# A change to a kernel

A Trainium2 kernel in raw Bass for eight cores. Each change is traced through the code before it is run; then its result is given, and at the end why.

## The inputs

From the reference program:

~~~python
kernel_name = 'mk_seq_postln_d1_jaxref_1024_e19dae'
def setup_inputs(seed: int = 0):
    np.random.seed(seed)
    _w = jnp.asarray
    def _L0_attn_setup():
        import jax, jax.numpy as jnp
        import numpy as np
        B, T, D, H = (4, 8192, 1024, 16)
        EPS = 1e-05
        key = jax.random.key(seed)
        ks = jax.random.split(key, 10)
        s = 1.0 / np.sqrt(D)
        return {'x': jax.random.normal(ks[0], (B, T, D), jnp.float32), 'Wq': jax.random.normal(ks[1], (D, D), jnp.float32) * s, 'bq': jax.random.normal(ks[2], (D,), jnp.float32) * 0.01, 'Wk': jax.random.normal(ks[3], (D, D), jnp.float32) * s, 'bk': jax.random.normal(ks[4], (D,), jnp.float32) * 0.01, 'Wv': jax.random.normal(ks[5], (D, D), jnp.float32) * s, 'bv': jax.random.normal(ks[6], (D,), jnp.float32) * 0.01, 'Wh': jax.random.normal(ks[7], (D, D), jnp.float32) * s, 'bh': jax.random.normal(ks[8], (D,), jnp.float32) * 0.01, 'gamma': jnp.ones((D,), jnp.float32), 'beta': jnp.zeros((D,), jnp.float32)}
    _L0_attn_in = _L0_attn_setup()
    def _L0_ffn_setup():
        import jax, jax.numpy as jnp
        import numpy as np
        EPS = 1e-05
        def _quantize(W):
            gamma = jnp.mean(jnp.abs(W))
            return jnp.clip(jnp.round(W / (gamma + EPS)), -1.0, 1.0)
        key = jax.random.key(seed)
        k_x, k_w1, k_b1, k_w2, k_b2 = jax.random.split(key, 5)
        n_embd = 1024
        d_ff = 4 * n_embd
        B, S = (4, 4096)
        bound1 = 1.0 / np.sqrt(n_embd)
        bound2 = 1.0 / np.sqrt(d_ff)
        x = jax.random.normal(k_x, (B, S, n_embd), dtype=jnp.float32)
        W1 = jax.random.uniform(k_w1, (d_ff, n_embd), jnp.float32, -bound1, bound1)
        b1 = jax.random.uniform(k_b1, (d_ff,), jnp.float32, -bound1, bound1)
        W2 = jax.random.uniform(k_w2, (n_embd, d_ff), jnp.float32, -bound2, bound2)
        b2 = jax.random.uniform(k_b2, (n_embd,), jnp.float32, -bound2, bound2)
        return {'x': x, 'W1': W1, 'b1': b1, 'W2': W2, 'b2': b2}
    _L0_ffn_in = _L0_ffn_setup()
    _d = {
        "L0_attn_x": _L0_attn_in["x"],
        "L0_attn_Wq": _L0_attn_in["Wq"],
        "L0_attn_bq": _L0_attn_in["bq"],
        "L0_attn_Wk": _L0_attn_in["Wk"],
        "L0_attn_bk": _L0_attn_in["bk"],
        "L0_attn_Wv": _L0_attn_in["Wv"],
        "L0_attn_bv": _L0_attn_in["bv"],
        "L0_attn_Wh": _L0_attn_in["Wh"],
        "L0_attn_bh": _L0_attn_in["bh"],
        "L0_attn_gamma": _L0_attn_in["gamma"],
        "L0_attn_beta": _L0_attn_in["beta"],
        "L0_ffn_W1": _L0_ffn_in["W1"],
        "L0_ffn_b1": _L0_ffn_in["b1"],
        "L0_ffn_W2": _L0_ffn_in["W2"],
        "L0_ffn_b2": _L0_ffn_in["b2"],
    }
    _x0 = _d["L0_attn_x"]
    _d["L0_attn_x"] = jax.random.normal(jax.random.fold_in(jax.random.key(seed), 1), (32, 2048, 1024), dtype=_x0.dtype)
    del _x0
    return _d
~~~

## The kernel

This version passes the check below. Parts that the changes do not touch are left out, as marked.

~~~python
import contextlib
import numpy as np
import concourse.bass as bass
import concourse.mybir as mybir
from concourse.bass_utils import run_bass_kernel_spmd
F32 = mybir.dt.float32
BF16 = mybir.dt.bfloat16
F16 = mybir.dt.float16
F8 = mybir.dt.float8e4
AF = mybir.ActivationFunctionType
ALU = mybir.AluOpType
AX = mybir.AxisListType
P = 128
# ... lines 14 to 18 left out
FCN = FF // P
EPS = 1e-5
NG = 16
XS = 256.0
# ... lines 23 to 27 left out
def build_nc(B, T):
    TPB = T // P
    NT = B * TPB
    NP = NT // 2
    PPB = TPB // 2
    NSUP = NT // 4
    GPP = 2 * FCN // NP
    assert T % 512 == 0 and 2 * FCN == GPP * NP
    nc = bass.Bass("TRN2", target_bir_lowering=False)
    x_d = nc.dram_tensor("x", [B, T, D], F32, kind="ExternalInput").ap()
# ... lines 38 to 44 left out
    out_d = nc.dram_tensor("out", [B, T, D], F32, kind="ExternalOutput").ap()
    x2_d = nc.dram_tensor("x2scr", [B, T, D], F32, kind="Internal").ap()
    aform_d = nc.dram_tensor("aform", [NP, P, XFW], F16, kind="Internal").ap()
    xform_d = nc.dram_tensor("xform", [NT // 2, P, XFW], F16, kind="Internal").ap()
    a_d = nc.dram_tensor("ascr", [B, P, 2048], BF16, kind="Internal").ap()
# ... lines 50 to 57 left out
    with contextlib.ExitStack() as es:
        def place(at, tensors):
            made = []
            for name, shape, dt, size in tensors:
                made.append(nc.alloc_sbuf_tensor_at(name, [P] + shape, dt, offset=at))
                at += (size + 63) // 64 * 64
            assert at <= nc.sbuf_usable_end, at - nc.sbuf_usable_end
            return made, at
        base = (nc.sbuf_base + 63) // 64 * 64
        (id32, ones32, ones16, b1c, sm, st_r, st_b, st_e, bnst, mv, gcol, bt, gc, m6, m6r, sel), base = place(
            base, [
# ... lines 69 to 72 left out
                ("bt", [DC, 2], F32, 64), ("gc", [DC], F32, 32), ("m6", [6], F32, 24), ("m6r", [6], F32, 24),
                ("sel", [8], F32, 32)])
        (WF, aXT, BROW, HR, KB0, KB1, KB2, VB0, VB1, VB2, aT), abase = place(base, [
            ("WF", [2, 7, 2, 4, 512], BF16, 114688), ("aXT", [56, P], F16, 14336), ("BROW", [2, 1024], BF16, 4096),
            ("HR", [1024], BF16, 2048)] + [(f"KB{i}", [1024], F32, 4096) for i in range(3)]
            + [(f"VB{i}", [1024], F32, 4096) for i in range(3)] + [("aT", [512], F32, 2048)])
        KB, VB = (KB0, KB1, KB2), (VB0, VB1, VB2)
        (aSTG, XA, XB, EK0, EK1, V160, V161, AST, GW), _ = place(abase, [
            ("aSTG", [14, 512], F16, 14336), ("XA", [1024], F32, 4096), ("XB", [1024], F32, 4096),
            ("EK0", [2048], BF16, 4096), ("EK1", [2048], BF16, 4096), ("V160", [2048], BF16, 4096),
# ... lines 83 to 89 stand in the diff
            + [(f"XR{i}", [1024], F32, 4096) for i in range(4)] + [("hc16", [6, NT], BF16, 12 * NT)])
        A_sb, Q16, QT, XR = (A0, A1), (Q160, Q161), (QT0, QT1), (XR0, XR1, XR2, XR3)
        (BR,), _ = place(abase - 2048 - 4096 * 4, [("BR", [1024], F32, 4096)])
        (R16,), _ = place(abase - 2048 - 4096, [("R16", [2, 1024], BF16, 4096)])
        (W1F, W2Q, HST, RING, XT, STG, XN0, XN1, RES0, RES1, SNAP, HC, T1B, b2b), _ = place(base, [
            ("W1F", [7, 4, 2048], F8, 57344), ("W2Q", [FCN, 1024], F8, 32768),
            ("HST", [NG, 2, 2, 256], BF16, 32768), ("RING", [NR, 2, 2, 256], BF16, NR * 2048),
# ... lines 97 to 101 left out
        XN, RES = (XN0, XN1), (RES0, RES1)
        qbase = base + 57344 + 32768
        (QL0, QL1, QL2, QL3, QLT, QA21), _ = place(qbase, [
# ... lines 105 to 107 left out
        def sem(name):
            return es.enter_context(nc.semaphore(name))
        P_K = es.enter_context(nc.psum_tensor("P_K", [P, 1024], F32))
        P_V = es.enter_context(nc.psum_tensor("P_V", [P, 1024], F32))
        P_A = es.enter_context(nc.psum_tensor("P_A", [P, 512], F32))
        P_SP = es.enter_context(nc.psum_tensor("P_SP", [P, 512], F32))
        P_T = es.enter_context(nc.psum_tensor("P_T", [P, 1024], F32))
# ... lines 115 to 117 left out
        P_O = (P_K, P_V)
        X_P, Y_P, Z_P = (P_A, P_SP), P_T[:, 0:512], P_T[:, 512:1024]
        d_c0, d_c1, d_c2, d_b1 = sem("d_c0"), sem("d_c1"), sem("d_c2"), sem("d_b1")
        d_xa, d_xb, d_gw, d_br = sem("d_xa"), sem("d_xb"), sem("d_gw"), sem("d_br")
        d_wl = (sem("d_wl0"), sem("d_wl1"))
        d_aform, d_axt = sem("d_aform"), (sem("d_axt0"), sem("d_axt1"), sem("d_axt2"))
        d_ast, d_ald = sem("d_ast"), (sem("d_ald0"), sem("d_ald1"))
        d_xr = (sem("d_xr0"), sem("d_xr1"), sem("d_xr2"), sem("d_xr3"))
        d_qst, d_qt = (sem("d_qst0"), sem("d_qst1")), (sem("d_qt0"), sem("d_qt1"))
        d_x2st = (sem("d_x2st0"), sem("d_x2st1"), sem("d_x2st2"), sem("d_x2st3"))
        d_out = (sem("d_out0"), sem("d_out1"))
        v_const, pe_br, v_brow = sem("v_const"), sem("pe_br"), sem("v_brow")
        s_ws, v_wcomb, s_whi, v_wf = sem("s_ws"), sem("v_wcomb"), sem("s_whi"), sem("v_wf")
        v_var, s_std, v_stat, s_xh = sem("v_var"), sem("s_std"), sem("v_stat"), sem("s_xh")
        v_acomb, s_ahi, v_alo = sem("v_acomb"), sem("s_ahi"), sem("v_alo")
        pe_2, pe_5, pe_7 = ((sem("pe_2a"), sem("pe_2b")), (sem("pe_5a"), sem("pe_5b")), (sem("pe_7a"), sem("pe_7b")))
        pe_3, pe_4 = (sem("pe_3a"), sem("pe_3b")), (sem("pe_4a"), sem("pe_4b"))
        pe_1, pe_6 = (sem("pe_1a"), sem("pe_1b")), (sem("pe_6a"), sem("pe_6b"))
        s_n1, s_n2, s_n3 = ((sem("s_n1a"), sem("s_n1b")), (sem("s_n2a"), sem("s_n2b")), (sem("s_n3a"), sem("s_n3b")))
        v_q11, v_q22 = (sem("v_q11a"), sem("v_q11b")), (sem("v_q22a"), sem("v_q22b"))
        v_q12, s_c21 = (sem("v_q12a"), sem("v_q12b")), (sem("s_c21a"), sem("s_c21b"))
        v_sub, s_exp, s_ehi, v_elo = sem("v_sub"), sem("s_exp"), sem("s_ehi"), sem("v_elo")
        v_vp, s_vhi, v_vlo, pe_a, v_asb = sem("v_vp"), sem("s_vhi"), sem("v_vlo"), sem("pe_a"), sem("v_asb")
        v_qn, pe_y, v_z0, v_zy = sem("v_qn"), sem("pe_y"), sem("v_z0"), sem("v_zy")
        v_var2, s_std2, v_fin, s_x2 = sem("v_var2"), sem("s_std2"), sem("v_fin"), sem("s_x2")
        s_gabs, v_gs, v_hc = sem("s_gabs"), sem("v_gs"), sem("v_hc")
        pe_gt, v_q, d_b2 = sem("pe_gt"), sem("v_q"), sem("d_b2")
        d_q = (sem("d_q0"), sem("d_q1"), sem("d_q2"), sem("d_q3"))
        d_xn, d_form, d_xt = (sem("d_xn0"), sem("d_xn1")), sem("d_form"), (sem("d_xt0"), sem("d_xt1"))
        v_comb, s_fhi, v_flo = sem("v_comb"), sem("s_fhi"), sem("v_flo")
        pe_p1, pe_p2, pe_p6, pe_p5, pe_p7, pe_p3, pe_p4 = (sem("pe_p1"), sem("pe_p2"), sem("pe_p6"), sem("pe_p5"),
                                                           sem("pe_p7"), sem("pe_p3"), sem("pe_p4"))
# ... lines 150 to 156 stand in the diff
        def c_sum(u): return sm[:, 48 + 16 * u:64 + 16 * u]
        def c_rcp(u): return sm[:, 80 + 16 * u:96 + 16 * u]
        GT0 = 112
        c128 = sm[:, 144:146]
        negc = sm[:, 146:148]
        epsc = sm[:, 151:152]
        SEL = ((sel[0:2, 0:1], sel[0:2, 1:2]), (sel[0:6, 2:3], sel[0:6, 3:4]))
# ... lines 164 to 171 left out
        F_P1, F_P2, F_P3, F_P4, F_P5, F_P6, F_P7 = range(7)
        FORMS = (F_P5, F_P1, F_P6, F_P7, F_P3, F_P2, F_P4)
        FPOS = {F_P1: 0, F_P2: 1, F_P6: 2, F_P5: 3, F_P7: 4, F_P3: 5, F_P4: 6}
        XGRP = ((0, 2), (2, 5), (5, 7))
        def tile_of(s, hi, sub):
            return 4 * s + 2 * sub + hi
# ... lines 178 to 184 left out
        def sync_program(sp):
            sp.dma_start(out=id32[:], in_=ident_d).then_inc(d_c0, 16)
            sp.dma_start(out=gc[:, :], in_=w_d["gamma"].rearrange("(c p) -> p c", p=P),
# ... lines 188 to 195 left out
            def aforms_in(n, grp):
# ... lines 197 to 199 left out
                if n >= 1:
                    sp.wait_ge((pe_2, pe_7, pe_3)[grp][1], n)
# ... lines 202 to 244 left out
            def forms_in(s):
                for u in range(2):
                    sp.wait_ge(d_form, 16 * (2 * s + u + 1))
                    if u == 0 and s >= 1:
                        sp.wait_ge(pe_p4, NG * s)
# ... lines 250 to 254 left out
            for s in range(NSUP):
                if s + 1 < NSUP:
                    tokens_in(2 * s + 2)
                forms_in(s)
                if s + 1 < NSUP:
                    forms_out(2 * s + 2)
                    tokens_in(2 * s + 3)
                    forms_out(2 * s + 3)
        def gpsimd_program(g):
            def x_in(q):
                if q >= 1:
                    g.wait_ge(v_alo, 7 * q)
                g.dma_start(out=XA[:, :], in_=rows(x_d, 2 * q)).then_inc(d_xa, 16)
                g.dma_start(out=XB[:, :], in_=rows(x_d, 2 * q + 1)).then_inc(d_xb, 16)
# ... lines 269 to 275 stand in the diff
            def bias_in(w):
                if w >= 1:
                    g.wait_ge(pe_br, 4 * w)
                g.dma_start(out=BR[0:1, :], in_=w_d[BIAS[w]].unsqueeze(0)).then_inc(d_br, 16)
            x_in(0)
            bias_in(0)
            for i in range(8):
                w_in(i)
                if i == 5:
                    bias_in(1)
# ... lines 286 to 304 stand in the diff
            for i in range(8, 16):
                w_in(i)
                if i == 13:
                    bias_in(3)
            def a_in(b):
                if b >= 2:
                    g.wait_ge(pe_y, TPB * (b - 1))
                g.dma_start(out=A_sb[b % 2][:, :, :].rearrange("p a b -> p (a b)"),
                            in_=a_d[b]).then_inc(d_ald[b % 2], 16)
# ... lines 314 to 317 left out
            g.wait_ge(d_ast, 16 * B)
            for b in range(min(2, B)):
                a_in(b)
            for p in range(NP + 2):
                if p >= 2 and (p - 2) % PPB == 0 and p - 2 >= PPB and (p - 2) // PPB + 1 < B:
                    a_in((p - 2) // PPB + 1)
                if 1 <= p <= NP:
                    for u in range(2):
# ... lines 326 to 331 stand in the diff
                if p >= 2:
                    x2_out(p - 2, 0)
                if 1 <= p <= NP:
                    for u in range(2):
                        g.wait_ge(v_elo, 2 * (NP + p - 1) + u + 1)
                        g.dma_start(out=q_d[2 * (p - 1) + u], in_=Q16[u][:, :]).then_inc(d_qst[u], 16)
# ... lines 338 to 341 left out
            for e in range(NT):
                s, hi, sub = e // 4, (e // 2) % 2, e % 2
                if e >= 2:
                    g.wait_ge(d_out[e % 2], 16 * (e // 2))
                g.dma_start(out=RES[e % 2][:, :], in_=rows(x2_d, tile_of(s, hi, sub))).then_inc(d_res[e % 2], 16)
                g.wait_ge(d_res[e % 2], 16 * (e // 2 + 1))
                g.tensor_tensor(out=RES[e % 2][:, :], in0=RES[e % 2][:, :], in1=b2b[:, :],
                                op=ALU.add).then_inc(g_b2, 1)
                if e >= 1:
                    s1, hi1, sub1 = (e - 1) // 4, ((e - 1) // 2) % 2, (e - 1) % 2
                    g.wait_ge(v_o, e)
                    g.dma_start(out=rows(out_d, tile_of(s1, hi1, sub1)),
                                in_=RES[(e - 1) % 2][:, :]).then_inc(d_out[(e - 1) % 2], 16)
            g.wait_ge(v_o, NT)
            g.dma_start(out=rows(out_d, NT - 1), in_=RES[(NT - 1) % 2][:, :]).then_inc(d_out[(NT - 1) % 2], 16)
            g.wait_ge(d_out[0], 16 * (NT // 2))
            g.wait_ge(d_out[1], 16 * (NT // 2))
        def vector_program(v):
# ... lines 360 to 362 left out
            v.memset(AST[:], 0.0)
# ... lines 364 to 400 left out
            def aforms(q):
# ... lines 402 to 416 left out
                aform_lo(q, 5, F_P6, xal)
                v.drain()
                aform_lo(q, 6, F_P3, xah)
            def wform_lo(i, k, f, src):
                v.wait_ge(s_whi, 7 * i + k + 1)
                s, kc = (i // 4) % 2, i % 4
# ... lines 423 to 434 stand in the diff
                wform_lo(i, 0, F_P7, aT[:, :])
                v.drain()
                wform_lo(i, 1, F_P5, b12)
                wform_lo(i, 2, F_P1, b11)
                v.drain()
                v.tensor_tensor(out=b11, in0=b22, in1=b12, op=ALU.subtract).then_inc(v_wcomb, 1)
# ... lines 441 to 443 left out
                wform_lo(i, 4, F_P3, b22)
# ... lines 445 to 448 left out
            def bias_rows(w):
                rows_, out = ((2, BROW[0:2, w % 2, :]) if w < 3 else (6, HR[0:6, :]))
                sel_hi, sel_lo = SEL[0 if w < 3 else 1]
                v.wait_ge(pe_br, 4 * (w + 1))
# ... lines 453 to 470 left out
            def c12(s, n):
                dst = buf((KB, VB)[s], n, 1)[:, 512:1024]
                v.wait_ge(s_n2[s], n + 1)
                v.wait_ge(pe_3[s], n + 1)
# ... lines 475 to 499 left out
            def sm_elo(n, u):
                v.wait_ge(s_ehi, 2 * n + u + 1)
                v.tensor_tensor(out=EK[u][:, 1024:2048], in0=buf(KB, n, u)[:, :], in1=EK[u][:, 0:1024],
                                op=ALU.subtract).then_inc(v_elo, 1)
            def sm_vlo(n, u):
                v.wait_ge(s_vhi, 2 * n + u + 1)
                v.tensor_tensor(out=V16[u][:, 1024:2048], in0=buf(VB, n, u)[:, :], in1=V16[u][:, 0:1024],
                                op=ALU.subtract).then_inc(v_vlo, 1)
            def copy_A(b):
                v.wait_ge(pe_a, (b + 1) * TPB)
                if b >= 1:
                    v.wait_ge(d_ast, 16 * b)
                for lo in range(2):
                    for e in range(2):
                        hp = e * 64
                        src = P_T[hp:hp + 64, 0:512].rearrange("p (c w) -> p c w", w=64)
                        dst = [AST[hp:hp + 64, i, :].rearrange("p (c w) -> p c w", w=128)[:, :, hp:hp + 64]
# ... lines 517 to 519 left out
                        else:
                            ins = v.scalar_tensor_tensor(out=dst[1], in0=src, scalar=1.0 / XS, in1=dst[0],
                                                         op0=ALU.mult, op1=ALU.subtract)
                    v.drain()
                ins.then_inc(v_asb, 1)
# ... lines 525 to 537 left out
            for p in range(NP + 1):
                live, prev, ahead = p < NP, p >= 1, p + 2 < NP
                if p >= 2 and (p - 1) % PPB == 0:
                    copy_A((p - 1) // PPB - 1)
# ... lines 542 to 576 left out
            copy_A(B - 1)
# ... lines 578 to 601 left out
            def sm_qlo(p, u):
# ... lines 603 to 608 left out
                v.engine_nop().then_inc(v_elo, 1)
# ... lines 610 to 673 left out
            for w in range(2):
                ins = v.reduce_sum(out=sm[:, GT0 + w:GT0 + w + 1], in_=gcol[:, w * FCN:(w + 1) * FCN], axis=AX.X)
            ins.then_inc(v_gs, 1)
# ... lines 677 to 690 left out
            for k in range(4):
                a11, a12, a22 = W1F[:, F_P1, k, :], W1F[:, F_P2, k, :], W1F[:, F_P4, k, :]
                s4, s1, s2, s3 = W1F[:, F_P3, k, :], W1F[:, F_P5, k, :], W1F[:, F_P6, k, :], W1F[:, F_P7, k, :]
# ... lines 694 to 704 left out
            for n in range(16, 32):
                c = 2 * (n - 16)
                ternary(n, 1, W2Q[:, c:c + 2, :].rearrange("p c d -> p (c d)"))
            v.drain()
            xa, xb = XN0, XN1
            def form_src(f):
                return {F_P5: T1B[:, :], F_P1: xa[:, 0:512], F_P6: xa[:, 0:512], F_P7: xb[:, 0:512],
                        F_P3: xb[:, 512:1024], F_P2: xa[:, 512:1024], F_P4: xa[:, 512:1024]}[f]
# ... lines 713 to 734 left out
            def make_form(n, k):
                if k >= 1:
                    form_lo(n, k - 1)
                elif n >= 1:
                    v.wait_ge(d_form, 16 * n)
                if k < 7:
                    combine(n, k)
# ... lines 742 to 748 stand in the diff
                if hi == 0 and sub == 1:
                    v.wait_ge(pe_ring, NG * (s + 1))
                else:
                    v.wait_ge(pe_end, 3 * s + 1 + hi * (1 + sub))
                v.tensor_tensor(out=r[:, :], in0=r[:, :], in1=P_O[sub][:, :], op=ALU.add).then_inc(v_r2, 1)
                v.drain()
                for q in range(2):
# ... lines 756 to 761 stand in the diff
                v.scalar_tensor_tensor(out=mv[:, e % 2, 4:5], in0=mv[:, e % 2, 0:1], scalar=-1.0,
                                       in1=mv[:, e % 2, 3:4], op0=ALU.mult, op1=ALU.mult)
                v.drain()
                v.tensor_scalar(out=r[:, :], in0=r[:, :], scalar1=mv[:, e % 2, 3:4], scalar2=mv[:, e % 2, 4:5],
                                op0=ALU.mult, op1=ALU.add).then_inc(v_o, 1)
            for s in range(NSUP):
                for g in range(NG):
                    n = s * NG + g
                    hc = HC[:, n % 2, :, :]
                    v.wait_ge(pe_p2, n + 1)
                    v.wait_ge(s_1, n + 1)
                    v.tensor_tensor(out=hc[:, 0, :], in0=Y_P[:, 0:256], in1=SNAP[:, 0, :],
# ... lines 774 to 779 stand in the diff
                                    op=ALU.add).then_inc(v_c22, 1)
                    v.wait_ge(pe_p3, n + 1)
                    v.tensor_tensor(out=hc[:, 1, :], in0=Z_P[:, 0:256], in1=SNAP[:, 1, :],
                                    op=ALU.add).then_inc(v_c12, 1)
                    ring = RING[:, n % NR, :, :, :]
                    v.wait_ge(s_h22, n + 1)
                    v.wait_ge(s_h21, n + 1)
                    v.wait_ge(s_h1, n + 1)
                    if n >= NR:
                        v.wait_ge(pe_ring, n - NR + 1)
                    v.tensor_copy(out=ring[:, 0, :, :], in_=hc[:, 0:4:2, :])
                    v.drain()
# ... lines 792 to 804 stand in the diff
                a.activation(out=mv[:, :, 2], in_=mv[:, :, 1], func=AF.Sqrt, bias=epsc, scale=1.0).then_inc(s_std, 1)
            def xhat(q):
                a.wait_ge(v_stat, q + 1)
                a.activation(out=XA[:, :], in_=XA[:, :], func=AF.Identity, bias=st_b[:, 2 * q:2 * q + 1],
                             scale=st_r[:, 2 * q:2 * q + 1])
                a.activation(out=XB[:, :], in_=XB[:, :], func=AF.Identity, bias=st_b[:, 2 * q + 1:2 * q + 2],
                             scale=st_r[:, 2 * q + 1:2 * q + 2]).then_inc(s_xh, 1)
            def aform_hi(q, ks):
                xal, xah, xbl, xbh = XA[:, 0:512], XA[:, 512:1024], XB[:, 0:512], XB[:, 512:1024]
                for k in ks:
                    f, src, sums = ((F_P5, aT[:, :], 1), (F_P1, xal, 1), (F_P7, xbl, 2), (F_P2, xah, 2),
                                    (F_P4, xbh, 2), (F_P6, xal, 3), (F_P3, xah, 4))[k]
                    a.wait_ge(v_acomb, 4 * q + sums)
# ... lines 818 to 837 stand in the diff
                elif n < NP:
                    a.wait_ge(v_vlo, 2 * n + u + 1)
                else:
                    a.wait_ge(v_z0, 2 * (n - NP) + u + 1)
            def keep1(s, n):
                a.wait_ge(pe_1[s], n + 1)
                if n >= 2:
                    taken(s, n - 2, 1)
                a.copy(out=buf((KB, VB)[s], n, 1)[:, 0:512], in_=BX[s]).then_inc(s_n1[s], 1)
            def keep2(s, n):
                a.wait_ge(pe_6[s], n + 1)
                a.copy(out=buf((KB, VB)[s], n, 1)[:, 512:1024], in_=BX[s]).then_inc(s_n2[s], 1)
            def keep3(s, n):
# ... lines 851 to 853 left out
                a.copy(out=(KB, VB)[s][2][:, 512:1024], in_=BX[s]).then_inc(s_n3[s], 1)
            def c21(s, n):
                a.wait_ge(pe_4[s], n + 1)
                a.copy(out=(KB, VB)[s][2][:, 0:512], in_=BX[s]).then_inc(s_c21[s], 1)
            def exp(n, u):
                kb = buf(KB, n, u)
                a.wait_ge(v_sub, 2 * n + u + 1)
                a.activation(out=kb[:, :], in_=kb[:, :], func=AF.Exp, scale=1.0 / XS).then_inc(s_exp, 1)
                a.drain()
            def ek_hi(n, u):
                if n >= 1:
                    a.wait_ge(pe_a, 2 * (n - 1) + u + 1)
                a.copy(out=EK[u][:, 0:1024], in_=buf(KB, n, u)[:, :]).then_inc(s_ehi, 1)
            def v_hi(n, u):
                a.wait_ge(v_vp, 2 * n + u + 1)
                a.copy(out=V16[u][:, 0:1024], in_=buf(VB, n, u)[:, :]).then_inc(s_vhi, 1)
            def gabs(t):
                a.wait_ge(d_gw, 16 * (t + 1))
                a.activation(out=GW[:, :], in_=GW[:, :], func=AF.Abs, accum_out=gcol[:, t:t + 1]).then_inc(s_gabs, 1)
            a.wait_ge(v_const, 1)
            a.wait_ge(d_c1, 16)
# ... lines 875 to 891 stand in the diff
                if live:
                    keep1(1, p)
                if prev:
                    ek_hi(p - 1, 0)
                if live:
                    keep2(0, p)
                if prev:
                    v_hi(p - 1, 0)
                if ahead:
# ... lines 901 to 906 stand in the diff
                    keep3(0, p)
                if ahead:
                    xhat(p + 2)
                if live:
                    keep3(1, p)
                if prev:
# ... lines 913 to 916 left out
                if ahead:
                    aform_hi(p + 2, range(3))
                if live:
                    c21(1, p)
                if ahead:
                    aform_hi(p + 2, range(3, 7))
# ... lines 923 to 930 stand in the diff
                    a.wait_ge(d_qst[u], 16 * p)
                a.copy(out=Q16[u][:, 0:1024], in_=buf(KB, NP + p, u)[:, :]).then_inc(s_ehi, 1)
            def sqrt2(p, u):
                t = tile_no(p, u)
                a.wait_ge(v_var2, 2 * p + u + 1)
                a.activation(out=mv[:, u, 2:3], in_=mv[:, u, 1:2], func=AF.Sqrt, bias=st_e[:, t:t + 1],
                             scale=1.0).then_inc(s_std2, 1)
            def x2(p, u):
                m = 2 * p + u
                a.wait_ge(v_fin, m + 1)
                a.activation(out=XR[m % 4][:, :], in_=XR[m % 4][:, :], func=AF.Identity, bias=mv[:, u, 4:5],
                             scale=mv[:, u, 3:4]).then_inc(s_x2, 1)
# ... lines 943 to 975 left out
            def form_hi(n, k):
                f = FORMS[k]
                src = {F_P5: T1B[:, :], F_P1: XN0[:, 0:512], F_P6: XN0[:, 0:512], F_P7: XN1[:, 0:512],
                       F_P3: XN1[:, 512:1024], F_P2: XN0[:, 512:1024], F_P4: XN0[:, 512:1024]}[f]
# ... lines 980 to 982 left out
                a.activation(out=STG[:, 2 * f, :], in_=src, func=AF.Copy, scale=XS).then_inc(s_fhi, 1)
            def sqrt3(e):
                a.wait_ge(v_var3, e + 1)
                a.activation(out=mv[:, e % 2, 2:3], in_=mv[:, e % 2, 1:2], func=AF.Sqrt, bias=epsc,
                             scale=1.0).then_inc(s_std3, 1)
# ... lines 988 to 991 left out
            for s in range(NSUP):
                for g in range(NG):
                    n = s * NG + g
# ... lines 995 to 997 left out
                    if n >= 1:
                        a.wait_ge(v_c11, n)
                    a.copy(out=SNAP[:, 0, :], in_=xp[:, 0:256]).then_inc(s_1, 1)
                    a.wait_ge(pe_p6, n + 1)
                    if n >= 1:
                        a.wait_ge(v_c12, n)
# ... lines 1004 to 1009 stand in the diff
                    a.activation(out=hc[:, 3, :], in_=hc[:, 3, :], func=AF.Relu, bias=b1c[:, NG + g:NG + g + 1],
                                 scale=1.0 / XS).then_inc(s_h22, 1)
                    a.wait_ge(pe_p4, n + 1)
                    if n >= 2:
                        a.wait_ge(v_ring, n - 1)
                    a.activation(out=hc[:, 2, :], in_=xp[:, 0:256], func=AF.Relu, bias=b1c[:, NG + g:NG + g + 1],
                                 scale=1.0 / XS).then_inc(s_h21, 1)
# ... lines 1017 to 1023 stand in the diff
                w, kc = i // 4, i % 4
                m = 2 if w < 3 else 6
                pe.wait_ge(d_wl[i % 2], 32 * (i // 2 + 1))
                if kc == 0 and w >= 1:
                    pe.wait_ge(v_brow, w)
                    if w == 2:
                        pe.wait_ge(v_asb, B)
                for c in range(2):
                    for nh in range(2):
                        ins = pe.matmul(out=P_T[0:m, nh * 512:(nh + 1) * 512],
                                        lhsT=bt[:, kc + 4 * c, :] if w < 3 else m6[:, :],
                                        rhs=WL[i % 2][:, c, nh * 512:(nh + 1) * 512],
                                        start=kc == 0 and c == 0, stop=False, skip_group_check=True)
                if kc == 3:
                    pe.wait_ge(d_br, 16 * (w + 1))
                    for nh in range(2):
                        ins = pe.matmul(out=P_T[0:m, nh * 512:(nh + 1) * 512],
                                        lhsT=ones32[0:1, 0:2] if w < 3 else m6r[0:1, :],
                                        rhs=BR[0:1, nh * 512:(nh + 1) * 512], start=False, stop=True,
                                        skip_group_check=True)
                ins.then_inc(pe_br, 1)
            def bias(s, half, bank, start):
                pe.matmul(out=bank, lhsT=ones16[0:2, 0:128], rhs=BROW[0:2, s, half * 512:(half + 1) * 512],
                          start=start, stop=False, skip_group_check=True)
            def product(s, f, bank, start, stop):
                for kc in range(4):
                    for xp, wp in ((0, 0), (1, 0), (0, 1)):
                        ins = pe.matmul(out=bank, lhsT=aXT[:, (2 * FPOS[f] + xp) * 4 + kc, :],
                                        rhs=WF[:, s, f, wp, kc, :], start=start and kc == 0 and (xp, wp) == (0, 0),
                                        stop=stop and kc == 3 and wp == 1, skip_group_check=True)
                return ins
            def outer_A(p, u):
                m = 2 * p + u
                first, last = p % PPB == 0 and u == 0, p % PPB == PPB - 1 and u == 1
                pe.wait_ge(v_elo, m + 1)
                pe.wait_ge(v_vlo, m + 1)
                if first and p >= 1:
                    pe.wait_ge(v_asb, p // PPB)
                for h in range(H):
                    hp = (h % 2) * 64
                    for pi, (lo, ro) in enumerate(((0, 0), (1024, 0), (0, 1024))):
                        ins = pe.matmul(out=P_T[hp:hp + 64, (h // 2) * 64:(h // 2) * 64 + 64],
# ... lines 1066 to 1069 left out
                                        tile_position=(0, hp), skip_group_check=True)
                ins.then_inc(pe_a, 1)
            def q_times_A(p, u):
                m = 2 * p + u
                b = p // PPB
# ... lines 1075 to 1078 left out
                for nh in range(2):
                    pe.matmul(out=P_T[:, nh * 512:(nh + 1) * 512], lhsT=QT[u][:, 16, :],
                              rhs=HR[:, nh * 512:(nh + 1) * 512], start=True, stop=False, skip_group_check=True)
                for c in range(DC):
                    for lo, ro in ((0, 0), (1, 0), (0, 1)):
                        ins = pe.matmul(out=P_T[:, c * 128:(c + 1) * 128], lhsT=QT[u][:, 8 * lo + c, :],
                                        rhs=A_sb[b % 2][:, ro, c * 128:c * 128 + 128],
                                        start=False, stop=c % 4 == 3 and ro == 1, skip_group_check=True)
                ins.then_inc(pe_y, 1)
# ... lines 1088 to 1090 left out
            for n in range(2 * NP):
# ... lines 1092 to 1099 left out
                for s in range(2):
                    biased = not (plain and s == 1)
                    if p == 0:
                        pe.wait_ge(v_wf, 28 * (2 * ps + s + 1))
# ... lines 1104 to 1138 left out
                for s in range(2):
                    pe.wait_ge(v_q22[s], n + 1)
                    product(s, F_P3, BZ[s], False, True).then_inc(pe_3[s], 1)
# ... lines 1142 to 1149 left out
            def product(f, g, out, start, stop, done):
                for kc in range(4):
                    for part in range(2):
                        ins = pe.matmul(out=out[:, 0:256], lhsT=W1F[:, f, kc, g * 128:(g + 1) * 128],
                                        rhs=XT[:, (2 * f + part) * 4 + kc, :],
                                        start=start and kc == 0 and part == 0,
                                        stop=stop and kc == 3 and part == 1, skip_group_check=True)
                ins.then_inc(done, 1)
            def second_lo(s, g, frm, to):
                n = s * NG + g
# ... lines 1160 to 1167 stand in the diff
                                    rhs=W2Q[:, g + NG * ft, nh * 512:(nh + 1) * 512],
                                    start=g == 0 and ft == 0 and part == 0,
                                    stop=g == NG - 1 and ft == 1 and part == 1, skip_group_check=True)
                    if m == 7 and g == NG - 1:
# ... lines 1172 to 1192 stand in the diff
                    pe.wait_ge(d_xt[u], 16 * (s + 1))
                for g in range(NG):
                    n = s * NG + g
                    xp = X_P[n % 2]
                    if n >= 2:
                        pe.wait_ge(s_h21, n - 1)
                    product(F_P1, g, xp, True, False, pe_p1)
# ... lines 1200 to 1226 stand in the diff
                sync_program(h)
            @block.gpsimd
            def _(h):
                gpsimd_program(h)
            @block.vector
            def _(h):
                vector_program(h)
            @block.scalar
            def _(h):
                scalar_program(h)
            @block.tensor
            def _(h):
# ... lines 1239 to 1269 left out
~~~

## The check

Each version is built for the chip and then run in the instruction-level simulator with its race detector on. The run must end, and the outputs must be finite and agree with the reference within bounds. A version can fail by a data race, a semaphore race, a deadlock, NaN or inf, wrong values, a read of memory that it has not written, or a refusal by the build. The simulator fills memory that was never written with NaN and refuses most reads of bytes that still belong to an earlier tile.

## Change 1, to the kernel above

~~~diff
--- before.py
+++ after.py
@@ -83,7 +83,9 @@
             ("V161", [2048], BF16, 4096), ("AST", [2, 1024], BF16, 4096), ("GW", [1024], F32, 4096)])
         EK, V16 = (EK0, EK1), (V160, V161)
         (WL0, WL1), _ = place(abase + 14336 + 8192, [("WL0", [2, 1024], F32, 8192), ("WL1", [2, 1024], F32, 8192)])
-        WL = (WL0, WL1)
+        (WS0,), _ = place(abase - 2048 - 4096 * 6, [("WS0", [2, 1024], F32, 8192)])
+        (WS1,), _ = place(abase - 2048 - 4096 * 3, [("WS1", [2, 1024], F32, 8192)])
+        WL, WS = (WL0, WL1), (WS0, WS1)
         (A0, A1, Q160, Q161, QT0, QT1, XR0, XR1, XR2, XR3, hc16), _ = place(abase, [
             ("A0", [2, 1024], BF16, 4096), ("A1", [2, 1024], BF16, 4096), ("Q160", [QW], BF16, 2 * QW),
             ("Q161", [QW], BF16, 2 * QW), ("QT0", [QW // P, P], BF16, 2 * QW), ("QT1", [QW // P, P], BF16, 2 * QW)]
@@ -150,7 +152,7 @@
         s_1, s_2, s_3, s_h1, s_h21, s_h22 = (sem("s_1"), sem("s_2"), sem("s_3"), sem("s_h1"), sem("s_h21"),
                                              sem("s_h22"))
         v_c11, v_c22, v_c12, v_ring, v_store = sem("v_c11"), sem("v_c22"), sem("v_c12"), sem("v_ring"), sem("v_store")
-        pe_ring, pe_end = sem("pe_ring"), sem("pe_end")
+        pe_ring, pe_end, pe_most = sem("pe_ring"), sem("pe_end"), sem("pe_most")
         d_res, g_b2 = (sem("d_res0"), sem("d_res1")), sem("g_b2")
         v_r2, v_var3, s_std3, v_o = sem("v_r2"), sem("v_var3"), sem("s_std3"), sem("v_o")
         def c_max(u): return sm[:, 16 + 16 * u:32 + 16 * u]
@@ -269,7 +271,8 @@
             def w_in(i):
                 w, kc = i // 4, i % 4
                 if i >= 2:
-                    g.wait_ge(v_wf, 7 * (i - 1))
+                    g.wait_ge(s_ws, i - 1)
+                    g.wait_ge(pe_br, i - 1)
                 for c in range(2):
                     g.dma_start(out=WL[i % 2][:, c, :],
                                 in_=w_d[WNAMES[w]][(kc + 4 * c) * P:(kc + 4 * c + 1) * P, :]).then_inc(d_wl[i % 2], 16)
@@ -286,19 +289,17 @@
             if NP > 1:
                 x_in(1)
             for p in range(NP):
-                if p + 2 < NP:
-                    x_in(p + 2)
-                if p >= 2 and (p - 1) % PPB == 0:
-                    b = (p - 1) // PPB - 1
-                    g.wait_ge(v_asb, b + 1)
-                    g.dma_start(out=a_d[b], in_=AST[:, :, :].rearrange("p a b -> p (a b)")).then_inc(d_ast, 16)
                 for t in range(GPP * p, GPP * (p + 1)):
                     if t >= 1:
                         g.wait_ge(s_gabs, t)
                     tile = w1_tile(t) if t < FCN else w2_tile(t - FCN)
                     g.dma_start(out=GW[:, :], in_=tile).then_inc(d_gw, 16)
-            if PPB * B > 1 and (NP - 1) % PPB == 0:
-                pass
+                    if t == GPP * p and p + 2 < NP:
+                        x_in(p + 2)
+                    if t == GPP * p and p >= 2 and (p - 1) % PPB == 0:
+                        b = (p - 1) // PPB - 1
+                        g.wait_ge(v_asb, b + 1)
+                        g.dma_start(out=a_d[b], in_=AST[:, :, :].rearrange("p a b -> p (a b)")).then_inc(d_ast, 16)
             g.wait_ge(v_asb, B)
             g.dma_start(out=a_d[B - 1], in_=AST[:, :, :].rearrange("p a b -> p (a b)")).then_inc(d_ast, 16)
             bias_in(2)
@@ -326,6 +327,7 @@
                         m = 2 * (p - 1) + u
                         if m == 0:
                             g.wait_ge(v_wf, 7 * 16)
+                            g.wait_ge(pe_br, 16)
                         if m >= 4:
                             g.wait_ge(d_x2st[m % 4], 16 * (m // 4))
                         g.dma_start(out=XR[m % 4][:, :], in_=rows(x_d, tile_no(p - 1, u))).then_inc(d_xr[m % 4], 16)
@@ -423,12 +425,9 @@
                 v.tensor_tensor(out=WF[:, s, f, 1, kc, :], in0=src, in1=WF[:, s, f, 0, kc, :],
                                 op=ALU.subtract).then_inc(v_wf, 1)
             def wforms(i):
-                w = WL[i % 2]
+                w = WS[i % 2]
                 b11, b12, b21, b22 = w[:, 0, 0:512], w[:, 0, 512:1024], w[:, 1, 0:512], w[:, 1, 512:1024]
-                if i < 12:
-                    v.wait_ge(s_ws, i + 1)
-                else:
-                    v.wait_ge(pe_br, i + 1)
+                v.wait_ge(s_ws, i + 1)
                 v.tensor_tensor(out=aT[:, :], in0=b22, in1=b12, op=ALU.subtract).then_inc(v_wcomb, 1)
                 v.drain()
                 v.tensor_tensor(out=b12, in0=b12, in1=b11, op=ALU.subtract).then_inc(v_wcomb, 1)
@@ -742,7 +741,7 @@
             for n in range(2):
                 for k in range(8):
                     make_form(n, k)
-            def finish(e):
+            def finish_sum(e):
                 s, hi, sub = e // 4, (e // 2) % 2, e % 2
                 r = RES[e % 2]
                 v.wait_ge(g_b2, e + 1)
@@ -756,6 +755,8 @@
                     v.bn_stats(out=bnst[:, e % 2, 6 * q:6 * q + 6], in_=r[:, q * 512:(q + 1) * 512])
                 v.drain()
                 v.bn_aggr(out=mv[:, e % 2, 0:2], in_=bnst[:, e % 2, :]).then_inc(v_var3, 1)
+            def finish_norm(e):
+                r = RES[e % 2]
                 v.wait_ge(s_std3, e + 1)
                 v.reciprocal(out=mv[:, e % 2, 3:4], in_=mv[:, e % 2, 2:3])
                 v.drain()
@@ -774,6 +775,8 @@
                                     op=ALU.add).then_inc(v_c11, 1)
                     if s + 1 < NSUP:
                         make_form(2 * s + 2 + g // 8, g % 8)
+                    if g == 2 and s >= 1:
+                        finish_norm(4 * s - 1)
                     v.wait_ge(pe_p7, n + 1)
                     v.wait_ge(s_3, n + 1)
                     v.tensor_tensor(out=hc[:, 3, :], in0=Z_P[:, 0:256], in1=SNAP[:, 2, :],
@@ -792,13 +795,18 @@
                     v.tensor_tensor(out=ring[:, 1, :, :], in0=hc[:, 0:4:2, :], in1=ring[:, 0, :, :],
                                     op=ALU.subtract).then_inc(v_ring, 1)
                     if g == 0 and s >= 1:
+                        v.wait_ge(pe_most, s)
+                    if g == 12 and s >= 1:
                         v.wait_ge(pe_end, 3 * s)
                     v.tensor_copy(out=HST[:, g, 0, :, :], in_=hc[:, 1:4:2, :])
                     v.drain()
                     v.tensor_tensor(out=HST[:, g, 1, :, :], in0=hc[:, 1:4:2, :], in1=HST[:, g, 0, :, :],
                                     op=ALU.subtract).then_inc(v_store, 1)
-                for e in range(4 * s, 4 * s + 4):
-                    finish(e)
+                    if g == 1 and s >= 1:
+                        finish_sum(4 * s - 1)
+                for e in range(4 * s, 4 * s + (4 if s == NSUP - 1 else 3)):
+                    finish_sum(e)
+                    finish_norm(e)
         def scalar_program(a):
             def sqrt1(q):
                 a.wait_ge(v_var, q + 1)
@@ -818,20 +826,33 @@
                     if k == 0 and q >= 1:
                         a.wait_ge(d_aform, 16 * q)
                     a.copy(out=aSTG[:, 2 * FPOS[f], :], in_=src).then_inc(s_ahi, 1)
-            def wforms_hi(i):
-                w, s, kc = WL[i % 2], (i // 4) % 2, i % 4
-                if i < 12:
-                    a.wait_ge(pe_br, i + 1)
-                    a.activation(out=w[:, 0, :], in_=w[:, 0, :], func=AF.Identity, scale=gc[:, kc:kc + 1])
-                    a.activation(out=w[:, 1, :], in_=w[:, 1, :], func=AF.Identity,
-                                 scale=gc[:, kc + 4:kc + 5]).then_inc(s_ws, 1)
+            def wscale(i):
+                kc = i % 4
+                a.wait_ge(d_wl[i % 2], 32 * (i // 2 + 1))
+                if i == 8:
+                    a.wait_ge(v_elo, 2 * NP)
+                    a.wait_ge(v_vlo, 2 * NP)
+                for c in range(2):
+                    if i < 12:
+                        ins = a.activation(out=WS[i % 2][:, c, :], in_=WL[i % 2][:, c, :], func=AF.Identity,
+                                           scale=gc[:, kc + 4 * c:kc + 4 * c + 1])
+                    else:
+                        ins = a.copy(out=WS[i % 2][:, c, :], in_=WL[i % 2][:, c, :])
+                ins.then_inc(s_ws, 1)
+            def wforms_hi(i, more):
+                w, s, kc = WS[i % 2], (i // 4) % 2, i % 4
                 if i == 8 or i == 12:
                     a.wait_ge(pe_4[s], NP)
+                    a.wait_ge(pe_3[s], NP)
                 b11, b12, b21, b22 = w[:, 0, 0:512], w[:, 0, 512:1024], w[:, 1, 0:512], w[:, 1, 512:1024]
                 for f, src, sums in ((F_P7, aT[:, :], 1), (F_P5, b12, 2), (F_P1, b11, 2), (F_P2, b21, 2),
                                      (F_P3, b22, 2), (F_P6, b11, 3), (F_P4, b21, 4)):
                     a.wait_ge(v_wcomb, 4 * i + sums)
                     a.copy(out=WF[:, s, f, 0, kc, :], in_=src).then_inc(s_whi, 1)
+                    if f == F_P3 and more:
+                        if i >= 1:
+                            a.wait_ge(v_wf, 7 * i)
+                        wscale(i + 1)
             def taken(s, n, u):
                 if s == 0:
                     a.wait_ge(v_elo, 2 * n + u + 1)
@@ -875,17 +896,17 @@
             sqrt1(0)
             xhat(0)
             aform_hi(0, range(7))
+            wscale(0)
             for i in range(8):
-                wforms_hi(i)
+                wforms_hi(i, i < 7)
             if NP > 1:
                 sqrt1(1)
                 xhat(1)
                 aform_hi(1, range(7))
+            a.wait_ge(v_wf, 7 * 8)
             for p in range(NP + 1):
                 live, prev, ahead = p < NP, p >= 1, p + 2 < NP
                 if live:
-                    for t in range(GPP * p, GPP * p + GPP // 2):
-                        gabs(t)
                     keep1(0, p)
                 if prev:
                     exp(p - 1, 0)
@@ -901,6 +922,8 @@
                     sqrt1(p + 2)
                 if live:
                     keep2(1, p)
+                    for t in range(GPP * p, GPP * p + GPP // 2):
+                        gabs(t)
                 if prev:
                     exp(p - 1, 1)
                 if live:
@@ -923,8 +946,9 @@
                 if live:
                     for t in range(GPP * p + GPP // 2, GPP * (p + 1)):
                         gabs(t)
+            wscale(8)
             for i in range(8, 16):
-                wforms_hi(i)
+                wforms_hi(i, i < 15)
             def q_hi(p, u):
                 a.wait_ge(v_qn, 2 * p + u + 1)
                 if p >= 1:
@@ -1004,6 +1028,8 @@
                     a.copy(out=SNAP[:, 1, :], in_=xp[:, 0:256]).then_inc(s_2, 1)
                     if s + 1 < NSUP and g % 8 < 7:
                         form_hi(2 * s + 2 + g // 8, g % 8)
+                    if g == 2 and s >= 1:
+                        sqrt3(4 * s - 1)
                     a.wait_ge(pe_p7, n + 1)
                     a.copy(out=SNAP[:, 2, :], in_=xp[:, 0:256]).then_inc(s_3, 1)
                     a.wait_ge(v_c22, n + 1)
@@ -1017,7 +1043,7 @@
                     a.wait_ge(v_c12, n + 1)
                     a.activation(out=hc[:, 0:2, :], in_=hc[:, 0:2, :], func=AF.Relu, bias=b1c[:, g:g + 1],
                                  scale=1.0 / XS).then_inc(s_h1, 1)
-                for e in range(4 * s, 4 * s + 4):
+                for e in range(4 * s, 4 * s + (4 if s == NSUP - 1 else 3)):
                     sqrt3(e)
         def tensor_program(pe):
             def bias_row(i):
@@ -1160,8 +1186,10 @@
                 if frm == 0:
                     pe.wait_ge(v_ring, n + 1)
                     if g == 0 and s >= 1:
+                        pe.wait_ge(v_r2, 4 * s - 1)
+                for m in range(frm, to):
+                    if m == 8 and g == 0 and s >= 1:
                         pe.wait_ge(v_r2, 4 * s)
-                for m in range(frm, to):
                     sub, ft, part, nh = m // 8, m // 4 % 2, m // 2 % 2, m % 2
                     ins = pe.matmul(out=P_O[sub][:, nh * 512:(nh + 1) * 512],
                                     lhsT=RING[:, n % NR, part, ft, sub * 128:(sub + 1) * 128],
@@ -1172,21 +1200,28 @@
                         ins.then_inc(pe_end, 1)
                     if m == 15:
                         ins.then_inc(pe_ring, 1)
-            def second_hi(s, sub):
-                if sub == 0:
-                    pe.wait_ge(v_store, NG * (s + 1))
-                pe.wait_ge(v_r2, 4 * s + sub + 1)
-                for g in range(NG):
-                    for ft in range(2):
-                        for part in range(2):
-                            for nh in range(2):
-                                ins = pe.matmul(out=P_O[sub][:, nh * 512:(nh + 1) * 512],
-                                                lhsT=HST[:, g, part, ft, sub * 128:(sub + 1) * 128],
-                                                rhs=W2Q[:, g + NG * ft, nh * 512:(nh + 1) * 512],
-                                                start=g == 0 and ft == 0 and part == 0,
-                                                stop=g == NG - 1 and ft == 1 and part == 1,
-                                                skip_group_check=True)
-                ins.then_inc(pe_end, 1)
+            def second_hi(s, sub, frm, to):
+                if frm == 0:
+                    if sub == 0:
+                        pe.wait_ge(v_store, NG * (s + 1))
+                    pe.wait_ge(v_r2, 4 * s + sub + 1)
+                for m in range(frm, to):
+                    g, ft, part, nh = m // 8, m // 4 % 2, m // 2 % 2, m % 2
+                    ins = pe.matmul(out=P_O[sub][:, nh * 512:(nh + 1) * 512],
+                                    lhsT=HST[:, g, part, ft, sub * 128:(sub + 1) * 128],
+                                    rhs=W2Q[:, g + NG * ft, nh * 512:(nh + 1) * 512],
+                                    start=g == 0 and ft == 0 and part == 0,
+                                    stop=g == NG - 1 and ft == 1 and part == 1,
+                                    skip_group_check=True)
+                    if m == 95 and sub == 1:
+                        ins.then_inc(pe_most, 1)
+                    if m == 127:
+                        ins.then_inc(pe_end, 1)
+            def second(s, g, frm, to):
+                if g >= 2:
+                    second_lo(s, g - 2, frm, to)
+                elif s >= 1:
+                    second_hi(s - 1, 1, 96 + 16 * g + frm, 96 + 16 * g + to)
             pe.wait_ge(v_q, 32)
             for s in range(NSUP):
                 for u in range(2):
@@ -1200,27 +1235,24 @@
                     if n >= 1:
                         pe.wait_ge(v_c11, n)
                     product(F_P2, g, Y_P, True, True, pe_p2)
-                    if g >= 2:
-                        second_lo(s, g - 2, 0, 4)
+                    second(s, g, 0, 4)
                     pe.wait_ge(s_1, n + 1)
                     product(F_P6, g, xp, False, False, pe_p6)
                     if n >= 1:
                         pe.wait_ge(v_c12, n)
                     product(F_P5, g, Z_P, True, False, pe_p5)
-                    if g >= 2:
-                        second_lo(s, g - 2, 4, 8)
+                    second(s, g, 4, 8)
                     pe.wait_ge(s_2, n + 1)
                     product(F_P7, g, xp, False, False, pe_p7)
-                    if g >= 2:
-                        second_lo(s, g - 2, 8, 16)
+                    second(s, g, 8, 16)
                     pe.wait_ge(v_c22, n + 1)
                     product(F_P3, g, Z_P, False, True, pe_p3)
                     pe.wait_ge(s_3, n + 1)
                     product(F_P4, g, xp, False, True, pe_p4)
                 second_lo(s, NG - 2, 0, 16)
                 second_lo(s, NG - 1, 0, 16)
-                second_hi(s, 0)
-                second_hi(s, 1)
+                second_hi(s, 0, 0, 128)
+                second_hi(s, 1, 0, 128 if s == NSUP - 1 else 96)
         with nc.Block() as block:
             @block.sync
             def _(h):
~~~

### Trace

1. Hunks in order.
- New names `WS0` (at `abase - 2048 - 4096*6`) and `WS1` (at `abase - 2048 - 4096*3`), 8192 bytes each.
- New semaphore `pe_most`.
- `w_in` waits `s_ws` and `pe_br` instead of `v_wf`.
- GpSimd loop: the `GW` load for the first `t` moves ahead of `x_in` and the `AST` store; a `pass` block is removed.
- `XR` loads also wait `pe_br` 16.
- `wforms` reads `WS` and always waits `s_ws`.
- `finish` splits into `finish_sum`/`finish_norm`; tile 4s+3 is deferred into supertile s+1 at g=1 and g=2.
- `HST` guards: `pe_most` at g=0, `pe_end` at g=12.
- Scalar: `wscale` fills `WS` from `WL`; `wforms_hi` calls it one ahead; `v_wf` 56 is awaited before the main loop; half of `gabs` moves; `sqrt3` is deferred.
- Tensor: `second_lo` waits split by sub; `second_hi` takes ranges; the last 32 matmuls of sub 1 move into the next supertile.

2. Placement. Below `abase` come aT (2048), then VB2, VB1, VB0, KB2, KB1, KB0 going down. `WS0` starts at KB0 and covers KB0, KB1. `WS1` starts at VB0 and covers VB0, VB1. `BR` (−4 tensors) is KB2 and `R16` (−1) is VB2. No overlap among the four. `WL0` is EK0+EK1 and `WL1` is V160+V161, as before. No growth at the top.

3. WL reuse. Trip i overwrites what trip i−2 held. Its readers are now scalar `wscale(i-2)` (which brings `s_ws` to i−1) and PE `bias_row(i-2)` (`pe_br` i−1). `w_in` waits both at i−1. The `d_wl` count for i=8 is 32·5=160, from trips 0,2,4,6,8. No second pair on one `d_wl` is in flight before the first was awaited, so no partial increments can mix.

4. WS reuse. `wscale(i+1)` writes the slot of i−1 after `a.wait_ge(v_wf, 7 * i)`, so all seven lo forms of i−1 are done; the scalar's own reads precede on its queue, and each lo waited on `s_whi`. For i=0 the slot is untouched. Can that wait cycle? Scalar is already past `v_wcomb` 4i+2, so Vector has left `wforms(i-1)`. Closed.

5. Deadlock over bias rows. `bias_row(4)` needs `v_brow` 1, from `bias_rows(0)`, whose call site is left out. In the passing code `wforms(4)` needed `s_ws` 5, hence `pe_br` 5, hence `v_brow` 1, so the call stands before `wforms(4)`. Now `wforms_hi(3)` contains `wscale(4)`, which needs `w_in(4)`: `s_ws` 3, `pe_br` 3. Both are available. `wscale(5)` needs `pe_br` 4, met without `v_brow`. `w_in(6)` needs `pe_br` 5, met once `bias_rows(0)` runs. At i=12 the same shape holds: `wscale(12)` needs `pe_br` 11, and `w_in(14)` needs `pe_br` 13 after `bias_rows(2)`. `bias_in(3)` at 13 needs 12. No cycle.

6. Are KB/VB free when WS is live? First pass: `a.wait_ge(v_wf, 7 * 8)` stands before the first `keep1`; Vector's own writes follow its `wforms` in order. EK and V16 writes: scalar no longer waits `pe_br` 8, but `keep1` waits `pe_1`, incremented by matmuls that follow the early bias rows on PE. The Trainium skill's TensorE page says matmuls complete in program order, so PE's WL reads have ended.

7. Second pass. `wscale(8)` waits `v_elo` and `v_vlo` at 2·NP, after the last Vector reads in `sm_elo`/`sm_vlo`, which themselves follow the scalar reads. `wscale(9)` comes later on that queue. At the end, PE may start the Q pass for s=0 at `v_wf` 84, while i=15 still reads `WS1`. Could scalar overwrite it? `keep1(0, NP)` writes a KB buffer, not VB; i=14's `WS0` is already finished because scalar passed `v_wcomb` 64. Writes to VB wait `pe_1[1]`, behind PE's `v_wf` 112. Closed.

8. Forms. `wscale` reads `gc` with column `kc + 4*c`, the former scaling, and copies for i≥12, where no scaling existed. Scalar waits `d_c1` before all of this; the line that names `gc`'s semaphore is left out, and `d_c1` has no other evident reader there. WF overwrite now waits both `pe_4` and `pe_3`, a stronger guard.

9. Later names over WL. With QT[u] using index 16, QW is at least 2176, so QT1 starts at about 21248 and ends at 25600, crossing WL0 at 22528. XR0–XR3 cover the rest. XR loads wait `v_wf` 112 and `pe_br` 16. QT1 is filled from a `q_d` store issued after those waits on the GpSimd queue, so it inherits them. Closed.

10. GpSimd loop with NP=32, PPB=8, GPP=2. At p, `GW` for t=2p waits `s_gabs` 2p, met at the end of scalar trip p−1; then `x_in(p+2)` waits `v_alo` 7(p+2), whose forms belong to trip p−1. Scalar trip p reaches `sqrt1(p+2)` before its first `gabs`, which needs only loads already issued. At p=9,17,25 the `v_asb` wait now blocks t=2p+1 only; before, it blocked both. The wait is weaker than it was. The AST stores are b=0,1,2 then 3: four, as `16 * B` asks.

11. PE accumulation. In s+1, g=0 runs matmuls 96–111 of `second_hi(s, 1)` in pieces 4, 4, 8; g=1 runs 112–127. `start` is only at m=0 and `stop` at g=15. These land on P_V, and the first `second_lo` of s+1 comes at g=2. P_K restarts after `v_r2` 4(s+1)−1, which covers tile 4s+2; P_V restarts at m=8 after 4(s+1), which covers tile 4s+3. So neither bank pair is written while Vector reads it.

12. `HST`. m=95 is g index 11, so `pe_most` = s frees entries 0–11 for supertile s; entries 12–15 are freed by `pe_end` = 3s, raised at m=127 in g=1. Vector reaches the g=12 wait after that. At g=0 `pe_most` was raised before PE entered s, so nothing cycles.

13. Deferred finish. Vector at the end of g=1 waits `pe_end` 3s; PE reaches it using only g≤1 values. PE's g=2 P_V part then waits `v_r2` 4s, which that finish supplies. `sqrt3(4s-1)` at scalar g=2 needs `v_var3` from g=1. `finish_norm` waits `s_std3` before `pe_p7`; scalar reaches `sqrt3` after `pe_p6` and its form copy, whose combine stands earlier on Vector. PE's P6 needs `s_1` and `v_ring` for g=0. No loop.

14. Tile order. Sums, square roots and norms stay 0,1,2,…; the last supertile takes four. Slot `mv[:, 1]` of tile 4s−1 is not reused until 4s+1. GpSimd loads tile 4s−1 after tile 4s−3's store; that needs no later norm. Counts match `v_o` and `d_out`.

15. No fault found. The riskiest new access is scalar's write of `WS` over KB/VB, closed by `a.wait_ge(v_wf, 7 * 8)`, `a.wait_ge(v_elo, 2 * NP)` and `a.wait_ge(v_vlo, 2 * NP)`. Next is the `HST` overwrite, closed by `pe_most` and `pe_end`. Residual doubt sits in left-out lines such as `gc`'s load. The forecast is a pass.

Verdict before the run: it passes the check (chance of passing: 85 in 100).

### Result

The version passed the check. It also gave the right result on a Trainium2 chip.

## Why change 1 passed

A near version failed with a data race:

~~~text
RaceCondition: Single-core race (core 0)
WRITE(XR0_89) without proper synchronization with prior op READ(WL0_79) which is PE instruction #8704, but this WRITE is only synchronized with PE instructions through #8702. The current op is SDMA packets on SWDGE queue 0 (qPoolDynamic) engines 0,1,2,3,4,5,6,7,8,9,10,11,12,13,14,15 (#170 on engine 0).
Prior Instruction I-32065 :  PE Matmult out=[dt.float32@P_T_set+512:[[1024, 6], [1, 512]]] in=[dt.float32@WL0_79_set+512:[[2048, 128], [1, 512]], dt.float32@m6_56_set:[[6, 128], [1, 6]]] start_tensor_calc=False stop_tensor_calc=False tile_size=(128, 32) tile_position=(0, 0) 
[cut]
~~~

From that version to this one:

~~~diff
--- before.py
+++ after.py
@@ -328,4 +328,5 @@
                         if m == 0:
                             g.wait_ge(v_wf, 7 * 16)
+                            g.wait_ge(pe_br, 16)
                         if m >= 4:
                             g.wait_ge(d_x2st[m % 4], 16 * (m // 4))
~~~

The easiest place to break was the first `XR` load. `wscale` now scales or copies `WL` into `WS`, and `wforms` no longer contains `v.wait_ge(pe_br, i + 1)`. So `g.wait_ge(v_wf, 7 * 16)` shows only that Vector and Scalar are done; it says nothing about PE's last two bias rows, whose matmuls still read `WL[i % 2]` directly.

In the near version the last PE count that Pool waits for before those loads, among the printed lines, is in `w_in(15)`: `g.wait_ge(pe_br, i - 1)`, that is 14. That covers bias rows 0 to 13. The message names a PE read of WL0 at +512 into six partitions of P_T with start False. Six rows mean w = 3, WL0 means i = 12 or 14, and at +512 (c = 0, nh = 1) `start` would be True for i = 12. The reader is therefore row 14, and the writer is the load into `XR0`, which overlaps `WL0`.

`g.wait_ge(pe_br, 16)` covers rows 14 and 15, and so both `WL` buffers. The rule is in the code and the message: the writer's waits must cover the last reader on another engine, directly or through another engine's wait. The change removed the indirect wait, and this line replaces it.

The trace in hindsight. The forecast was right. Step 9 decided it: "XR loads wait `v_wf` 112 and `pe_br` 16". Step 15 ranks the `WS` writes and `HST` above it, but the near run failed at `XR0` over `WL0`.

Step 11 is false in "`start` is only at m=0": the condition `g == 0 and ft == 0 and part == 0` holds for m = 0 and m = 1, one per `nh`, and in `second_lo` also for m = 8 and 9.

Step 6 rested on left-out lines for the place of the early bias rows, step 5 for the `bias_rows` calls, step 8 for `gc`'s load and step 9 for the `QT1` load. The pass settles these for the simulator, and the chip gave the right result.

To carry over. When a change gives a buffer's compute path its own copy, list every engine that still reads the original, and check that the waits or drains before whatever next overwrites those bytes cover the last read of each, directly or through another engine's wait.
